# A change to a kernel

A Trainium2 kernel in raw Bass. Each change is traced through the code before it is run; then its result is given, and at the end why.

## The inputs

From the reference program:

~~~python
kernel_name = 'mk_vit_tower_d2_tok_img768_r4_b35e6d'
~~~

The reference program's inputs, by name, type and shape:

~~~text
x: float32 [16, 96, 96, 3]
L0_tok_W_proj: float32 [768, 192]
L0_tok_b_proj: float32 [192]
L0_tok_cls_token: float32 [1, 1, 192]
L0_tok_pos_embedding: float32 [37, 192]
L0_attn_ln1_g: float32 [192]
L0_attn_ln1_b: float32 [192]
L0_attn_Wq: float32 [192, 192]
L0_attn_bq: float32 [192]
L0_attn_Wk: float32 [192, 16]
L0_attn_bk: float32 [16]
L0_attn_Wv: float32 [192, 16]
L0_attn_bv: float32 [16]
L0_attn_ln2_g: float32 [192]
L0_attn_ln2_b: float32 [192]
L0_attn_Wg: float32 [192, 8]
L0_attn_bg: float32 [8]
L0_attn_W1: float32 [8, 192, 768]
L0_attn_b1: float32 [8, 768]
L0_attn_W2: float32 [8, 768, 192]
L0_attn_b2: float32 [8, 192]
L0_ffn_w1: float32 [192, 96]
L0_ffn_b1: float32 [96]
L0_ffn_w2: float32 [96, 8]
L0_ffn_b2: float32 [8]
L0_ffn_down_w: float32 [8, 192, 256]
L0_ffn_down_b: float32 [8, 256]
L0_ffn_up_w: float32 [8, 256, 192]
L0_ffn_gamma: float32 [192]
L0_ffn_beta: float32 [192]
L1_attn_w_qkv: float32 [192, 576]
L1_attn_w_proj: float32 [192, 192]
L1_attn_b_proj: float32 [192]
L1_attn_temperature: float32 [12, 1, 1]
L1_ffn_slots: float32 [64, 192]
L1_ffn_scale: float32 [64]
L1_ffn_fc1_weight: float32 [64, 192, 768]
L1_ffn_fc1_bias: float32 [64, 768]
L1_ffn_fc2_weight: float32 [64, 768, 192]
L1_ffn_fc2_bias: float32 [64, 192]
L1_ffn_norm_weight: float32 [192]
~~~

## The kernel

This version passes the check below. Parts that the changes do not touch are left out, as marked.

~~~python
from contextlib import ExitStack
import numpy as np
import concourse.bass as bass
from concourse import mybir
F32 = mybir.dt.float32
I32 = mybir.dt.int32
ALU = mybir.AluOpType
ACT = mybir.ActivationFunctionType
X = mybir.AxisListType.X
B, IMG, PATCH, CH = 16, 96, 16, 3
D = 192
KH = D // 2
S = (IMG // PATCH) ** 2 + 1
NTOK = B * S
IPT = 3
TR = IPT * S
TT = -(-B // IPT)
NPAD = TR * TT
LAST = NTOK - (TT - 1) * TR
NH = NTOK // 2
HEADS, HD = 12, 16
HH = HEADS // 2
HW = HH * S
NE = 8
FF = 768
FT = FF // 128
DZ = 256
ZT = DZ // 128
SLOTS = 64
# ... lines 30 to 36 left out
LN_EPS = 1e-5
RT = 128
NRT = (NTOK + NE * (RT - 1)) // RT
LEVELS = -(-NTOK // RT)
CONSTS = {}
# ... lines 42 to 49 left out
def constant_table():
    c = np.zeros((128, NCONST), np.float32)
    def put(name, a):
        lo, hi = CONSTS[name]
# ... lines 54 to 62 left out
    cos, sin = np.cos(ang), np.sin(ang)
# ... lines 64 to 78 left out
def bcast(ap, axis, n):
    ap = ap.unsqueeze(axis)
    shape = list(ap.shape)
    shape[axis] = n
    return ap.broadcast_to(shape)
def vit_tower(nc, w, consts, out):
    with ExitStack() as ctx:
        def sb(name, shape, dtype=F32):
            return ctx.enter_context(nc.sbuf_tensor(name, shape, dtype))
        sems = {}
        def sem(name):
            if name not in sems:
                sems[name] = ctx.enter_context(nc.semaphore(name))
            return sems[name]
        ps = ctx.enter_context(nc.psum_tensor("ps", [128, 8, 512], F32))
# ... lines 94 to 99 left out
        def carve(which, parts, n):
            lo = at[which]
            at[which] = lo + n
            assert at[which] <= QP * 3 * FF
            return (wa, wb)[which][0:parts, lo:lo + n]
# ... lines 105 to 107 left out
        downr = carve(0, KH, 2 * 2 * DZ).rearrange("p (u k f) -> p u k f", u=2, k=2)
        upr = carve(0, 128, 2 * ZT * D).rearrange("p (u j d) -> p u j d", u=2, j=ZT)
# ... lines 110 to 117 left out
        ob = carve(1, 128, 2 * D).rearrange("p (u d) -> p u d", u=2)
        at[1] = 0
        hT = carve(1, 128, (ZT + 1) * NPAD).rearrange("p (m n) -> p m n", m=ZT + 1)
        ohT = carve(1, 128, NPAD)
        xs = carve(1, RT, 2 * D).rearrange("p (u d) -> p u d", u=2)
        xk = carve(1, KH + 1, 2 * 2 * RT).rearrange("p (u k n) -> p u k n", u=2, k=2)
        hs = carve(1, RT, 2 * FF).rearrange("p (u f) -> p u f", u=2)
# ... lines 125 to 130 stand in the diff
        ntile = carve(1, TR, 3 * NE).rearrange("p (n e) -> p n e", n=3)
        below = carve(1, TR, NE * NE).rearrange("p (a b) -> p a b", a=NE)
        owner = carve(1, 1, NRT * NE).rearrange("p (t e) -> p t e", t=NRT)
# ... lines 134 to 140 stand in the diff
            lo, hi = CONSTS[name]
            return cst[0:parts, lo:hi]
        ident = const("ident")
        h = sb("h", [TR, TT, D])
# ... lines 145 to 151 stand in the diff
        nw = sb("nw", [TR, D])
        st = sb("st", [TR, TT, 6])
        mv = sb("mv", [TR, TT, 2])
        rs = sb("rs", [TR, 8])
        ve = sb("ve", [TR, 8])
        rs2 = sb("rs2", [TR, 8])
        rs3 = sb("rs3", [TR, 8])
        m6 = sb("m6", [TR, 4, TT])
        sst = sb("sst", [SLOTS, 12])
        place = sb("place", [TR, TT], I32)
        tile_expert = sb("tile_expert", [1, NRT], I32)
        xsorted = nc.dram_tensor("xsorted", (NRT * RT, D), F32).ap()
# ... lines 164 to 176 stand in the diff
                v = v.rearrange(f"p ({' '.join(names)}) -> p {' '.join(names)}", **dict(zip(names, dims)))
            return v
        posr = share(TR, D)
        addr = share(TR, D)
# ... lines 181 to 188 stand in the diff
        b2pad = share(128, D)
        w1s = share(KH, 2, KH)
# ... lines 191 to 193 left out
        downb = share(128, 2, ZT)
        gamma = share(TR, D)
        beta = share(TR, D)
        wqkv1 = share(KH, 2, 3 * D)
        wpr1 = share(KH, 2, D)
# ... lines 199 to 206 stand in the diff
        den = share(128, 2, HEADS)
        lg = share(TR, TT, NE)
# ... lines 209 to 212 left out
        used[0] = 0
# ... lines 214 to 217 left out
        hid = share(128, FF)
# ... lines 219 to 222 left out
        mxd = share(SLOTS, 2, B)
        mxc = share(TR, 2, TT)
        disp = cmT[0:SLOTS, :]
        def load(eng, dst, src, name):
            eng.dma_start(dst, src).then_inc(sem(name), 16)
# ... lines 228 to 238 left out
        N_TOK, N_ATT0, N_SMALL = 10, 6, 23
# ... lines 240 to 242 left out
        def w2_load(sp, u, e):
# ... lines 244 to 252 stand in the diff
        def fc2_load(sp, u, q, g):
            for s in (2 * q, 2 * q + 1):
                load(sp, fc2[:, u, s * FT * D:(s + 1) * FT * D], fc2d[g, s], f"ld_fc2_{u}_{q}")
# ... lines 256 to 275 left out
        def emb_out(m, n):
            return xT[:, m, 0:NTOK].rearrange("p (b s) -> p b s", s=S)[:, :, 1:S]\
# ... lines 278 to 280 left out
        def hid_out(k, par):
# ... lines 282 to 290 stand in the diff
        @block.sync
        def _(sp):
# ... lines 293 to 324 left out
            ):
                load(sp, dst, src, "ld_small")
# ... lines 327 to 330 left out
            for u in range(2):
# ... lines 332 to 338 stand in the diff
                fc1_load(sp, 0, q, 0)
# ... lines 340 to 363 left out
                load(sp, ysorted[(NRT - 2 + u) * RT:(NRT - 1 + u) * RT], ys[:, u], f"st_sorted_{u}")
# ... lines 365 to 372 stand in the diff
            replicate_v(sp)
            gather_heads(sp)
            for u in range(2):
                sp.wait_ge(sem(f"gather{u}"), 16 * PAIRS)
            for q in range(QP):
                fc2_load(sp, 1, q, 1)
            with sp.Fori(0, NG // 2 - 1) as g2:
# ... lines 380 to 391 left out
            rows = out.rearrange("b s d -> (b s) d")
# ... lines 393 to 405 left out
        def _(pe):
            idn = ident
            def mm(o, l, r, start=True, stop=True, **k):
                return pe.matmul(o, l, r, start=start, stop=stop, **k)
            def to_features(name, src):
                for j in range(TT // 2):
                    for i in range(2):
                        tt = 2 * j + i
                        pe.wait_ge(sem("rows"), TT * NORM[name] + tt + 1)
                        for c in range(2):
                            ins = pe.transpose(ps[0:KH, j, 256 * c + TR * i:256 * c + TR * i + TR],
                                               src[:, tt, KH * c:KH * c + KH], idn[0:TR, 0:TR])
                    ins.then_inc(sem("tp"), 1)
            def attention():
                def scores(j):
                    pe.wait_ge(sem("kblk"), j + 1)
                    if j >= 3:
                        pe.wait_ge(sem("s_read"), j - 2)
                    for c in range(2):
                        for i in range(2):
                            b = 2 * j + i
# ... lines 427 to 437 stand in the diff
                    for g in range(4):
# ... lines 439 to 444 stand in the diff
                        pe.wait_ge(sem("o_ready"), j - 1)
                    for g in range(4):
                        for i in range(2):
                            n = (64, S)[i]
                            ins = mm(ps[64 * i:64 * i + n, 5 + j % 2, 51 * g:51 * g + 51],
# ... lines 450 to 455 stand in the diff
                for v in range(2):
# ... lines 457 to 467 left out
                if k >= 1:
                    embed(pe, mm, k - 1)
            embed(pe, mm, KT - 1)
            pe.wait_ge(sem("emb_cols"), 4)
            for j in range(TT // 2):
                for i in range(2):
                    for c in range(2):
# ... lines 475 to 495 stand in the diff
                for k in range(2):
                    ins = mm(ps[0:TR, 6, NE * tt:NE * tt + NE], xT[:, k, TR * tt:TR * tt + TR], wg0[:, k, :],
# ... lines 498 to 501 left out
            mm(ps[0:TR, 5, 0:(TT + 1) * NE], before, oh[:].rearrange("p t e -> p (t e)"), True, False,
# ... lines 503 to 520 left out
            def tile_pair(p, last):
                for u in range(2):
# ... lines 523 to 525 left out
                    for n in range(2):
                        for k in range(2):
                            rows = KH + 1 - k
# ... lines 529 to 555 left out
            to_features("ffn", a)
            pe.wait_ge(sem("cols"), 3 * TURN["ffn"] + 3)
            for n in range(2):
                for k in range(2):
                    ins = mm(ps[0:KH, 6 + n, 0:NH], w1s[:, k, :], xT[:, k, NH * n:NH * n + NH], k == 0, k == 1)
            ins.then_inc(sem("router_mm"), 1)
            pe.wait_ge(sem("router_h"), 2)
# ... lines 563 to 580 stand in the diff
                        if tt >= 2:
                            pe.wait_ge(sem("ffn_y"), e * TT + tt)
# ... lines 583 to 591 stand in the diff
                for k in range(2):
                    ins = mm(ps[0:TR, 4 + tt // 2, D * (tt % 2):D * (tt % 2) + D], xT[:, k, TR * tt:TR * tt + TR],
# ... lines 594 to 608 left out
            for u in range(2):
                pe.wait_ge(sem(f"gather{u}"), 16 * PAIRS)
# ... lines 611 to 616 left out
            pe.wait_ge(sem("cols"), 3 * TURN["proj"] + 3)
            for tt in range(TT):
                for k in range(2):
                    ins = mm(ps[0:TR, 5 + tt // 2, D * (tt % 2):D * (tt % 2) + D], xT[:, k, TR * tt:TR * tt + TR],
# ... lines 621 to 623 left out
            to_features("tok", t)
            pe.wait_ge(sem("cols"), 3 * TURN["tok"] + 3)
# ... lines 626 to 637 stand in the diff
                ins = pe.transpose(ps[0:TR, 6, SLOTS * tt:SLOTS * tt + SLOTS], disp[:, TR * tt:TR * tt + TR],
                                   idn[0:SLOTS, 0:SLOTS])
# ... lines 640 to 655 left out
            with pe.Fori(0, NG // 2) as g2:
                for u in range(2):
# ... lines 658 to 662 left out
                    for q in range(QP):
                        pe.wait_ge(sem(f"ld_fc1_{u}_{q}"), g2 * 16 + 16)
# ... lines 665 to 676 left out
                    pe.wait_ge(sem("hid"), g * 2 + 2)
# ... lines 678 to 684 left out
                    for q in range(QP):
                        pe.wait_ge(sem(f"ld_fc2_{u}_{q}"), g2 * 32 + 32)
# ... lines 687 to 704 left out
                self.eng.wait_ge(self.sem, self.n)
# ... lines 706 to 720 stand in the diff
                                      ALU.subtract, ALU.mult).then_inc(sem("rows"), 1)
                dve.wait_ge(sem("rows"), TT * NORM[name] + TT)
            def attention():
                def before(j):
                    dve.wait_ge(sem("s_mm"), j + 1)
                    v = ps[:, j % 3, 0:HEADS * S].rearrange("p (h n) -> p h n", h=HEADS)
                    o = sc[:, j % 3, :].rearrange("p (h n) -> p h n", h=HEADS)
# ... lines 728 to 732 left out
                    dve.tensor_tensor(o, o, bcast(mx[:, j % 2, :], 2, S), ALU.subtract).then_inc(sem("s_sub"), 1)
                def after(j):
                    dve.wait_ge(sem("o_mm"), j + 1)
                    v = ps[0:101, 5 + j % 2, 0:204].rearrange("p (h d) -> p h d", h=HEADS)
                    step(dve.reciprocal(den[0:101, j % 2, :], v[:, :, HD:HD + 1].rearrange("p h o -> p (h o)")))
                    if j >= 2:
                        dve.wait_ge(sem(f"gather{j % 2}"), 32 * (j // 2))
                    dve.tensor_tensor(ob[0:101, j % 2, :].rearrange("p (h d) -> p h d", h=HEADS), v[:, :, 0:HD],
# ... lines 741 to 750 stand in the diff
            def first_max(src, mask):
                step(dve.tensor_reduce(m6[:, 0, :], src[:], X, ALU.max))
                step(dve.tensor_tensor(mask, src[:], bcast(m6[:, 0, :], 2, NE), ALU.is_equal))
                step(dve.tensor_tensor(key[:], mask, bcast(const("rev", TR), 1, TT), ALU.mult))
                step(dve.tensor_reduce(m6[:, 0, :], key[:], X, ALU.max))
                step(dve.tensor_tensor(mask, key[:], bcast(m6[:, 0, :], 2, NE), ALU.is_equal))
# ... lines 757 to 772 left out
            for j in range(TT // 2):
                dve.wait_ge(sem("emb_tp"), j + 1)
                ins = dve.tensor_tensor(h[:, 2 * j:2 * j + 2, :],
# ... lines 776 to 781 stand in the diff
            step(dve.tensor_tensor(sst[:, 8:9], sst[:, 6:7], sst[:, 6:7], ALU.mult))
# ... lines 783 to 799 stand in the diff
                    dve.wait_ge(sem("ld_att0"), 16 * N_ATT0)
                dve.tensor_tensor(qkv[:, 2 * j:2 * j + 2, :],
                                  ps[0:TR, 3 + j, 0:448].rearrange("p (i d) -> p i d", i=2),
                                  bcast(bqkv0[:], 1, 2), ALU.add).then_inc(sem("qkv0"), 1)
# ... lines 804 to 823 stand in the diff
            dve.wait_ge(sem("s0_exp"), 1)
            step(dve.tensor_scalar(s0[:, 1], s0[:, 0], float(HEADS), None, ALU.mult))
            step(dve.reciprocal(s0[:, 1], s0[:, 1]))
            step(dve.scalar_tensor_tensor(out=s0[:, 0], in0=s0[:, 0], scalar=float(HEADS), in1=s0[:, 1],
                                          op0=ALU.mult, op1=ALU.mult))
# ... lines 829 to 834 stand in the diff
            first_max(lg, oh1)
            dve.tensor_scalar(oh[:, TT - 1, :], oh[:, TT - 1, :], const("valid", TR), None, ALU.mult)\
# ... lines 837 to 839 left out
            step(dve.tensor_tensor(count, bcast(total, 2, LEVELS), bcast(const("level", TR), 1, NE), ALU.is_gt))
            step(dve.tensor_reduce(ntile[:, 0, :], count, X, ALU.add))
# ... lines 842 to 858 left out
            dve.tensor_copy(ohT[0:NE, 4 * TR:NPAD], ps[0:NE, 3, 0:2 * TR]).then_inc(sem("ohT"), 1)
# ... lines 860 to 873 left out
            def experts(name, gates):
                with dve.Fori(0, NE // 2) as e2:
                    for u in range(2):
# ... lines 877 to 881 left out
                        for tt in range(TT):
                            dve.wait_ge(sem(f"{name}_y_mm"), e * TT + (tt + 1))
                            dve.scalar_tensor_tensor(out=a[:, tt, :], in0=ps[0:TR, 4 + tt % 2, 0:D],
                                                     scalar=gcol[:, u, tt:tt + 1], in1=a[:, tt, :],
# ... lines 886 to 894 stand in the diff
            step(dve.tensor_reduce(m6[:, 0, :], lg[:], X, ALU.max))
            dve.tensor_tensor(lg[:], lg[:], bcast(m6[:, 0, :], 2, NE), ALU.subtract).then_inc(sem("router_sub"), 1)
            dve.wait_ge(sem("router_exp"), 1)
            step(dve.tensor_reduce(m6[:, 0, :], lg[:], X, ALU.add))
            step(dve.reciprocal(m6[:, 1, :], m6[:, 0, :]))
            step(dve.tensor_tensor(lg[:], lg[:], bcast(m6[:, 1, :], 2, NE), ALU.mult))
# ... lines 901 to 912 left out
            dve.tensor_tensor(gate[:], oh1, bcast(m6[:, 1, :], 2, NE), ALU.mult).then_inc(sem("ffn_y"), 1)
            step(dve.tensor_tensor(h[:], h[:], bcast(beta[:], 1, TT), ALU.add))
            experts("ffn", gate)
            stats(a).then_inc(sem("var"), 1)
            dve.wait_ge(sem("var"), VARIANCE["u"] + 1)
# ... lines 918 to 921 left out
            dve.wait_ge(sem("rstd"), ROOT["u"] + 1)
# ... lines 923 to 933 left out
            for j in range(TT // 2):
                dve.wait_ge(sem("proj_mm"), j + 1)
                ins = dve.tensor_tensor(h[:, 2 * j:2 * j + 2, :], h[:, 2 * j:2 * j + 2, :],
                                        ps[0:TR, 5 + j, 0:2 * D].rearrange("p (i d) -> p i d", i=2), ALU.add)
            step(ins)
            stats(h).then_inc(sem("var"), 1)
            dve.wait_ge(sem("var"), VARIANCE["tok0"] + 1)
            for tt in range(TT):
                dve.scalar_tensor_tensor(out=a[:, tt, :], in0=h[:, tt, :], scalar=mv[:, tt, 0:1], in1=nw[:],
# ... lines 943 to 948 stand in the diff
            dve.wait_ge(sem("rows"), TT * NORM["tok"] + TT)
            dve.wait_ge(sem("squares"), TT)
# ... lines 951 to 961 stand in the diff
                ins = dve.tensor_tensor(by_image(disp[:, NH * n:NH * n + NH]), by_image(ps[0:SLOTS, 4 + n, 0:NH]),
                                        bcast(mxd[:, 0, 8 * n:8 * n + 8], 2, S), ALU.subtract)
            ins.then_inc(sem("disp_sub"), 1)
            dve.wait_ge(sem("comb_mm"), 1)
            cps = ps[0:TR, 3, 0:TT * SLOTS].rearrange("p (t s) -> p t s", t=TT)
            step(dve.tensor_reduce(mxc[:, 0, :], cps, X, ALU.max))
            dve.tensor_tensor(comb[:], cps, bcast(mxc[:, 0, :], 2, SLOTS), ALU.subtract).then_inc(sem("comb_sub"), 1)
            dve.wait_ge(sem("disp_exp"), 1)
            dd = by_image(disp[:, 0:NTOK])
            step(dve.tensor_reduce(mxd[:, 0, :], dd, X, ALU.add))
            step(dve.reciprocal(mxd[:, 1, :], mxd[:, 0, :]))
            dve.tensor_tensor(dd, dd, bcast(mxd[:, 1, :], 2, S), ALU.mult).then_inc(sem("disp"), 1)
# ... lines 974 to 976 left out
            dve.tensor_tensor(comb[:], comb[:], bcast(mxc[:, 1, :], 2, SLOTS), ALU.mult).then_inc(sem("comb"), 1)
            dve.wait_ge(sem("disp_tp"), 1)
            dve.tensor_tensor(dmt[:], bcast(ps[0:TR, 6, 0:TT * SLOTS].rearrange("p (t s) -> p t s", t=TT), 2, IPT),
                              bcast(bcast(const("vmask", TR), 1, TT), 3, SLOTS), ALU.mult).then_inc(sem("dm"), 1)
# ... lines 981 to 998 left out
        def _(act):
            def columns(name, affine=None):
                for j in range(TT // 2):
                    act.wait_ge(sem("tp"), 3 * TURN[name] + j + 1)
                    lo, hi = 2 * TR * j, 2 * TR * j + 2 * TR
                    if affine is None:
                        act.activation(xT[:, :, lo:hi], ps[0:KH, j, :].rearrange("p (c n) -> p c n", c=2)[:, :, 0:2 * TR],
                                       ACT.Copy).then_inc(sem("cols"), 1)
# ... lines 1007 to 1010 left out
                    ins.then_inc(sem("cols"), 1)
            def attention():
                def values(j):
                    if j >= 2:
                        act.wait_ge(sem("o_mm"), j - 1)
                    for x in range(IPT):
                        ins = act.activation(
                            vblk[:, j % 2, :, 17 * x:17 * x + HD],
                            vrep[:, 2 * j:2 * j + 2, :].rearrange("p i (g n) -> p (i g) n", g=4)[:, :, HD * x:HD * x + HD],
                            ACT.Identity, scale=const("vmask", TR)[:, x:x + 1])
                    ins.then_inc(sem("vblk"), 1)
                def exps(j):
                    act.wait_ge(sem("s_sub"), j + 1)
                    act.activation(sc[:, j % 3, :], sc[:, j % 3, :], ACT.Exp, scale=HD ** -0.5).then_inc(sem("exp"), 1)
                act.wait_ge(sem("v_ones"), 1)
                act.wait_ge(sem("vrep"), 16 * 9)
                values(0)
# ... lines 1028 to 1041 stand in the diff
                    act.wait_ge(sem("patches_tp"), 2 * (k - 4) + 2)
                act.activation(rows_of(k), xin[:, 2 * k:2 * k + 2].rearrange("p r v c -> p v r c"), ACT.Copy)\
                    .then_inc(sem("patches_rows1"), 1)
                for kk in (k - 1, k):
                    act.wait_ge(sem("patches_tp"), 2 * kk + 2)
                    act.activation(patT[:, kk, 288:576], ps[0:KH, (2 * kk + 1) % 4, 0:288], ACT.Copy)\
# ... lines 1048 to 1050 left out
            for n in range(2):
                act.activation(emb_out(1, n), emb_in(1, n), ACT.Copy).then_inc(sem("emb_cols"), 1)
# ... lines 1053 to 1055 left out
            act.activation(s0[:, 0], s0[:, 0], ACT.Exp, scale=HD ** -0.5).then_inc(sem("s0_exp"), 1)
# ... lines 1057 to 1084 left out
            for n in range(2):
                act.activation(rT[:, NH * n:NH * n + NH], ps[0:KH, 6 + n, 0:NH], ACT.Gelu, bias=b1s[:, 0:1])\
# ... lines 1087 to 1089 left out
            with act.Fori(0, NE // 2) as e2:
                for u in range(2):
                    e = e2 * 2 + u
# ... lines 1093 to 1099 stand in the diff
                act.wait_ge(sem("qk1_mm"), q + 1)
                dst = (qT, kT)[q // 4]
                act.activation(dst[:, q // 2 % 2, NH * (q % 2):NH * (q % 2) + NH], ps[0:KH, q % 4, 0:NH], ACT.Copy)\
# ... lines 1103 to 1105 left out
            for tt in range(TT):
                act.wait_ge(sem("centred"), tt + 1)
# ... lines 1108 to 1113 stand in the diff
            act.activation(comb[:], comb[:], ACT.Exp).then_inc(sem("comb_exp"), 1)
            for c in range(3):
                act.wait_ge(sem("y_mm"), c + 1)
                act.activation(ycmp[64:128, c], ps[64:128, c, :].rearrange("p (b j) -> p j b", b=B), ACT.Copy)\
                    .then_inc(sem("y_copied"), 1)
            with act.Fori(0, NG) as g:
                act.wait_ge(sem("fc1_used"), g + 2)
                for n in range(2):
                    act.activation(hid[:, 384 * n:384 * n + 384], ps[:, n, 0:384], ACT.Gelu).then_inc(sem("hid"), 1)
                act.wait_ge(sem("cm_tp"), g + 2)
                act.activation(cmT[:, 3 * TR:NPAD], ps[:, 4, 0:3 * TR], ACT.Copy).then_inc(sem("cmT"), 1)
                act.wait_ge(sem("hidT_tp"), g * 2 + 2)
                for par in range(2):
                    act.activation(hid_out(1, par), hid_in(1, par), ACT.Copy).then_inc(sem("hidT"), 1)
        @block.gpsimd
        def _(pool):
# ... lines 1130 to 1135 stand in the diff
                if floor:
                    step(ins)
                    ins = pool.tensor_scalar(out_, out_, 1e5, None, ALU.min)
                ins.then_inc(sem("rstd"), 1)
            def keys():
                for j in range(B // 2):
                    if j >= 2:
                        pool.wait_ge(sem("s_mm"), j - 1)
                    for i in range(2):
                        b = 2 * j + i
                        for c in range(2):
                            ins = pool.tensor_tensor(kblk[:, j % 2, c, i, :].rearrange("p (x n) -> p x n", x=HH),
                                                     bcast(kT[:, c, S * b:S * b + S], 1, HH),
                                                     bcast(const("kmask", KH), 2, S), ALU.mult)
                    ins.then_inc(sem("kblk"), 1)
            plus = (LN_EPS, None, ALU.add)
            pool.memset(xT[:], 0.0)
            pool.memset(b2pad[:], 0.0)
            pool.memset(oh[:, TT, :], 0.0)
# ... lines 1155 to 1175 stand in the diff
            pool.wait_ge(sem("place"), 1)
            for tt in range(TT):
# ... lines 1178 to 1182 left out
            for tt in range(TT):
# ... lines 1184 to 1190 stand in the diff
            pool.tensor_copy(vblk[:].rearrange("p u n (x c) -> p (u n) x c", x=IPT)[:, :, :, HD],
# ... lines 1192 to 1206 stand in the diff
            pool.wait_ge(sem("y_copied"), 6)
            with pool.Fori(0, NG // 2) as g2:
# ... lines 1209 to 1230 left out
def kernel(**inputs):
# ... lines 1232 to 1239 left out
    table = constant_table()
# ... lines 1241 to 1246 left out
~~~

## The check

Each version is built for the chip and then run in the instruction-level simulator with its race detector on. The run must end, and the outputs must be finite and agree with the reference within bounds. A version can fail by a data race, a semaphore race, a deadlock, NaN or inf, wrong values, a read of memory that it has not written, or a refusal by the build. The simulator fills memory that was never written with NaN and refuses most reads of bytes that still belong to an earlier tile.

## Change 1, to the kernel above

~~~diff
--- before.py
+++ after.py
@@ -125,6 +125,7 @@
         hk = carve(1, 128, 2 * FT * RT).rearrange("p (u m n) -> p u m n", u=2, m=FT)
         ys = carve(1, RT, 2 * D).rearrange("p (u d) -> p u d", u=2)
         zeros = carve(1, RT, NRT // 2 * D)
+        krot, ktmp, kq = (carve(1, TR, TT * HD).rearrange("p (t d) -> p t d", t=TT) for _ in range(3))
         order = carve(1, TR, 2 * TR)
         before, ones = order[:, 0:TR], order[:, TR:2 * TR]
         count = carve(1, TR, NE * LEVELS).rearrange("p (e l) -> p e l", e=NE)
@@ -134,7 +135,7 @@
         owned = carve(1, 1, NRT)
         prow = carve(1, TR, TT * NE).rearrange("p (t e) -> p t e", t=TT)
         psum_row = carve(1, TR, TT)
-        zT = hT[:, 0:ZT, :]
+        zT = (hT[:, 0:ZT, :], hs.rearrange("p u f -> p (u f)")[:, 0:ZT * NPAD].rearrange("p (m n) -> p m n", m=ZT))
         rT = hT[0:KH, ZT, :]
         cst = sb("cst", [128, NKEEP])
         def const(name, parts=128):
@@ -145,7 +146,7 @@
         a = sb("a", [TR, TT, D])
         t = sb("t", [TR, TT, D])
         xT = sb("xT", [KH, 2, NPAD])
-        slT = sb("slT", [KH, 2, SLOTS])
+        slT = sb("slT", [KH, 2, 2 * SLOTS])
         slots = sb("slots", [SLOTS, D])
         slsc = sb("slsc", [SLOTS, 1])
         lnv = sb("lnv", [KH, 4, 2])
@@ -164,13 +165,13 @@
         ysorted = nc.dram_tensor("ysorted", (NRT * RT, D), F32).ap()
         fb1 = sb("fb1", [128, 2, FF])
         fb2 = sb("fb2", [128, 2, D])
-        shared = sb("shared", [128, 8416])
+        shared = sb("shared", [128, 8288])
         used = [0]
         def share(parts, *dims):
             n = int(np.prod(dims))
             lo = used[0]
             used[0] += n
-            assert used[0] <= 8416, used[0]
+            assert used[0] <= 8288, used[0]
             v = shared[0:parts, lo:lo + n]
             names = "abcd"[:len(dims)]
             if len(dims) > 1:
@@ -181,8 +182,6 @@
         wqkv0 = share(KH, 2, D + 2 * HD)
         bqkv0 = share(TR, D + 2 * HD)
         qkv = share(TR, TT, D + 2 * HD)
-        krot = share(TR, TT, HD)
-        ktmp = share(TR, TT, HD)
         s0 = share(TR, 2, TT, HEADS)
         wg0 = share(KH, 2, NE)
         bg0 = share(TR, NE)
@@ -199,8 +198,6 @@
         bpr1 = share(TR, D)
         temp = share(128, HEADS)
         dmask = share(128, HEADS, S)
-        rtmp = share(TR, TT, D)
-        used[0] -= TT * D
         sc = share(128, 3, HEADS * S)
         pT = share(TR, 2, 512)
         mx = share(128, 2, HEADS)
@@ -244,9 +241,10 @@
             load(sp, w2r[:, u], w2d[bass.ds(e, 1)].rearrange("o p m d -> p (o m) d"), f"ld_w2_{u}")
         def expert_of(sp, tile):
             return sp.value_load(tile_expert[0:1, bass.ds(tile, 1)], min_val=0, max_val=NE - 1)
-        def ffn_load(sp, u, e):
+        def down_load(sp, u, e):
             load(sp, downr[:, u], downd[e], f"ld_down_{u}")
             load(sp, downb[:, u], downbd[e], f"ld_down_{u}")
+        def up_load(sp, u, e):
             load(sp, upr[:, u], upd[e], f"ld_up_{u}")
         def fc1_load(sp, u, q, g):
             load(sp, fc1[:, u, q * 3 * FF:(q + 1) * 3 * FF], fc1d[g, q], f"ld_fc1_{u}_{q}")
@@ -282,9 +280,9 @@
             return hidT[:, 3 * k:3 * k + 3, par, :].rearrange("p m (q two b) -> p m q two b", q=QP, two=2)[:, :, :, par, :]
         def hid_in(k, par):
             return ps[:, 3 + k, 0:384].rearrange("p (m q two b) -> p m q two b", m=3, q=QP, two=2)[:, :, :, par, :]
-        NORM = {n: i for i, n in enumerate(("in0", "ln1", "ln2", "ffn", "ln3", "tok"))}
-        ROOT = {n: i for i, n in enumerate(("slots", "in0", "ln1", "ln2", "ffn", "u", "ln3", "tok0", "tok"))}
-        VARIANCE = {n: i for i, n in enumerate(("slots", "in0", "ln2", "ffn", "u", "ln3", "tok0"))}
+        NORM = {n: i for i, n in enumerate(("ln1", "ln2", "ffn", "ln3", "tok"))}
+        ROOT = {n: i for i, n in enumerate(("ln1", "in0", "slots", "ln2", "ffn", "u", "ln3", "tok0", "tok"))}
+        VARIANCE = {n: i for i, n in enumerate(("in0", "slots", "ln2", "ffn", "u", "ln3", "tok0"))}
         TURN = {n: i for i, n in enumerate(("ln1", "ln2", "ffn", "ln3", "proj", "tok"))}
         PAIRS = B // 2
         block = ctx.enter_context(nc.Block())
@@ -332,7 +330,8 @@
                 load(sp, xsorted[u * NRT // 2 * RT:(u + 1) * NRT // 2 * RT].rearrange("(k p) d -> p k d", p=RT),
                      zeros.rearrange("p (k d) -> p k d", d=D), f"st_sorted_{u}")
             for u in range(2):
-                ffn_load(sp, u, u)
+                down_load(sp, u, u)
+                up_load(sp, u, u)
             for u in range(2):
                 bias_load(sp, u, u)
             for q in range(QP):
@@ -365,8 +364,10 @@
             with sp.Fori(0, NE // 2 - 1) as e2:
                 for u in range(2):
                     e = e2 * 2 + u
-                    sp.wait_ge(sem("ffn_y_mm"), TT * e + TT)
-                    ffn_load(sp, u, e + 2)
+                    sp.wait_ge(sem("ffn_z"), e * 4 + 4)
+                    down_load(sp, u, e + 2)
+                    sp.wait_ge(sem("ffn_y_mm"), e * TT + TT)
+                    up_load(sp, u, e + 2)
             sp.wait_ge(sem("ffn_y_mm"), TT * NE)
             for q in range(QP):
                 fc1_load(sp, 1, q, 1)
@@ -427,11 +428,7 @@
                             ins = mm(ps[64 * i:64 * i + 64, j % 3, HW * c:HW * c + HW],
                                      qT[:, c, S * b:S * b + 64], kblk[:, j % 2, c, i, :])
                     ins.then_inc(sem("s_mm"), 1)
-                scores(0)
-                scores(1)
-                for j in range(PAIRS):
-                    if j + 2 < PAIRS:
-                        scores(j + 2)
+                def transposes(j):
                     pe.wait_ge(sem("exp"), j + 1)
                     if j >= 2:
                         pe.wait_ge(sem("pT"), j - 1)
@@ -439,6 +436,7 @@
                         ins = pe.transpose(ps[0:TR, 3 + j % 2, 128 * g:128 * g + 128],
                                            sc[:, j % 3, TR * g:TR * g + TR], idn)
                     ins.then_inc(sem("pT_mm"), 1)
+                def outputs(j):
                     pe.wait_ge(sem("pT"), j + 1)
                     pe.wait_ge(sem("vblk"), j + 1)
                     if j >= 2:
@@ -450,6 +448,15 @@
                                      pT[:, j % 2, 128 * g + 64 * i:128 * g + 64 * i + n],
                                      vblk[:, j % 2, 4 * i + g, :])
                     ins.then_inc(sem("o_mm"), 1)
+                scores(0)
+                scores(1)
+                for j in range(PAIRS + 1):
+                    if j + 2 < PAIRS:
+                        scores(j + 2)
+                    if j < PAIRS:
+                        transposes(j)
+                    if j >= 1:
+                        outputs(j - 1)
             pe.wait_ge(sem("ld_cst"), 16)
             pe.wait_ge(sem("ld_wproj"), 16)
             for k in range(KT):
@@ -475,21 +482,21 @@
                         ins = pe.transpose(ps[0:TR, j, D * i + KH * c:D * i + KH * c + KH],
                                            xT[:, c, TR * (2 * j + i):TR * (2 * j + i) + TR], idn[0:KH, 0:KH])
                 ins.then_inc(sem("emb_tp"), 1)
+            to_features("ln1", t)
+            pe.wait_ge(sem("cols"), 3 * TURN["ln1"] + 3)
+            pe.wait_ge(sem("ld_att0"), 16 * N_ATT0)
+            W3 = D + 2 * HD
+            for tt in range(TT):
+                for k in range(2):
+                    ins = mm(ps[0:TR, 3 + tt // 2, W3 * (tt % 2):W3 * (tt % 2) + W3],
+                             xT[:, k, TR * tt:TR * tt + TR], wqkv0[:, k, :], k == 0, k == 1)
+                if tt % 2:
+                    ins.then_inc(sem("qkv0_mm"), 1)
             pe.wait_ge(sem("slots_rows"), 1)
             for c in range(2):
                 ins = pe.transpose(ps[0:KH, 7, SLOTS * c:SLOTS * c + SLOTS], slots[:, KH * c:KH * c + KH],
                                    idn[0:SLOTS, 0:SLOTS])
             ins.then_inc(sem("slots_tp"), 1)
-            to_features("ln1", t)
-            pe.wait_ge(sem("cols"), 3 * TURN["ln1"] + 3)
-            pe.wait_ge(sem("ld_att0"), 16 * N_ATT0)
-            W3 = D + 2 * HD
-            for tt in range(TT):
-                for k in range(2):
-                    ins = mm(ps[0:TR, 3 + tt // 2, W3 * (tt % 2):W3 * (tt % 2) + W3],
-                             xT[:, k, TR * tt:TR * tt + TR], wqkv0[:, k, :], k == 0, k == 1)
-                if tt % 2:
-                    ins.then_inc(sem("qkv0_mm"), 1)
             to_features("ln2", t)
             pe.wait_ge(sem("cols"), 3 * TURN["ln2"] + 3)
             for tt in range(TT):
@@ -563,18 +570,21 @@
             for tt in range(TT):
                 ins = mm(ps[0:TR, 6, NE * tt:NE * tt + NE], rT[:, TR * tt:TR * tt + TR], w2s[:])
             ins.then_inc(sem("logits_mm"), 1)
-            pe.wait_ge(sem("ffn_y"), 1)
-            with pe.Fori(0, NE // 2) as e2:
+            def hidden(u, e2, after):
+                pe.wait_ge(sem(f"ld_down_{u}"), e2 * 32 + 32)
+                if after is not None:
+                    pe.wait_ge(sem("ffn_z"), after)
+                for j in range(ZT):
+                    for n in range(2):
+                        for k in range(2):
+                            ins = mm(ps[:, 2 * j + n, 0:NH], downr[:, u, k, j:DZ:ZT], xT[:, k, NH * n:NH * n + NH],
+                                     k == 0, k == 1)
+                        ins.then_inc(sem("ffn_z_mm"), 1)
+            def expert_pair(e2, last):
                 for u in range(2):
                     e = e2 * 2 + u
-                    pe.wait_ge(sem(f"ld_down_{u}"), e2 * 32 + 32)
-                    for j in range(ZT):
-                        for n in range(2):
-                            q = 2 * j + n
-                            for k in range(2):
-                                ins = mm(ps[:, q, 0:NH], downr[:, u, k, j:DZ:ZT], xT[:, k, NH * n:NH * n + NH],
-                                         k == 0, k == 1)
-                            ins.then_inc(sem("ffn_z_mm"), 1)
+                    if not (last and u):
+                        hidden(1 - u, e2 + u, e * 4 + 4)
                     pe.wait_ge(sem("ffn_z"), e * 4 + 4)
                     pe.wait_ge(sem(f"ld_up_{u}"), e2 * 16 + 16)
                     for tt in range(TT):
@@ -583,9 +593,13 @@
                         else:
                             pe.wait_ge(sem("ffn_y"), e * TT + 1)
                         for j in range(ZT):
-                            ins = mm(ps[0:TR, 4 + tt % 2, 0:D], zT[:, j, TR * tt:TR * tt + TR], upr[:, u, j, :],
+                            ins = mm(ps[0:TR, 4 + tt % 2, 0:D], zT[u][:, j, TR * tt:TR * tt + TR], upr[:, u, j, :],
                                      j == 0, j == ZT - 1)
                         ins.then_inc(sem("ffn_y_mm"), 1)
+            hidden(0, 0, None)
+            with pe.Fori(0, NE // 2 - 1) as e2:
+                expert_pair(e2, False)
+            expert_pair(NE // 2 - 1, True)
             to_features("ln3", t)
             pe.wait_ge(sem("cols"), 3 * TURN["ln3"] + 3)
             for tt in range(TT):
@@ -626,12 +640,12 @@
             pe.wait_ge(sem("slT"), 1)
             for n in range(2):
                 for k in range(2):
-                    ins = mm(ps[0:SLOTS, 4 + n, 0:NH], slT[:, k, :], xT[:, k, NH * n:NH * n + NH], k == 0, k == 1)
-            ins.then_inc(sem("disp_mm"), 1)
-            for tt in range(TT):
-                for k in range(2):
-                    ins = mm(ps[0:TR, 3, SLOTS * tt:SLOTS * tt + SLOTS], xT[:, k, TR * tt:TR * tt + TR],
-                             slT[:, k, :], k == 0, k == 1)
+                    ins = mm(ps[:, 4 + n, 0:NH], slT[:, k, :], xT[:, k, NH * n:NH * n + NH], k == 0, k == 1)
+                ins.then_inc(sem("disp_mm"), 1)
+            pe.wait_ge(sem("logits"), 2)
+            for tt in range(TT):
+                ins = pe.transpose(ps[0:TR, 3, SLOTS * tt:SLOTS * tt + SLOTS], hid[0:SLOTS, TR * tt:TR * tt + TR],
+                                   idn[0:SLOTS, 0:SLOTS])
             ins.then_inc(sem("comb_mm"), 1)
             pe.wait_ge(sem("disp"), 1)
             for tt in range(TT):
@@ -706,15 +720,16 @@
         @block.vector
         def _(dve):
             step = Steps(dve, "dve_step")
-            def stats(src):
-                for tt in range(TT):
-                    ins = dve.bn_stats(st[:, tt, :], src[:, tt, :])
-                step(ins)
+            def stats(src, done=False):
+                if not done:
+                    for tt in range(TT):
+                        ins = dve.bn_stats(st[:, tt, :], src[:, tt, :])
+                    step(ins)
                 for tt in range(TT):
                     ins = dve.bn_aggr(mv[:, tt, :], st[:, tt, :])
                 return ins
-            def normalise(name, src, dst):
-                stats(src).then_inc(sem("var"), 1)
+            def normalise(name, src, dst, done=False):
+                stats(src, done).then_inc(sem("var"), 1)
                 dve.wait_ge(sem("rstd"), ROOT[name] + 1)
                 for tt in range(TT):
                     dve.tensor_scalar(dst[:, tt, :], src[:, tt, :], mv[:, tt, 0:1], rs[:, tt:tt + 1],
@@ -741,10 +756,11 @@
                                       bcast(den[0:101, j % 2, :], 2, HD), ALU.mult).then_inc(sem("o_ready"), 1)
                 before(0)
                 before(1)
-                for j in range(PAIRS):
+                for j in range(PAIRS + 1):
                     if j + 2 < PAIRS:
                         before(j + 2)
-                    after(j)
+                    if j >= 1:
+                        after(j - 1)
                 for u in range(2):
                     dve.wait_ge(sem(f"gather{u}"), 16 * PAIRS)
             oh1 = oh[:, 0:TT, :]
@@ -776,6 +792,16 @@
                                         ps[0:TR, j, 0:2 * D].rearrange("p (i d) -> p i d", i=2),
                                         bcast(posr[:], 1, 2), ALU.add)
             step(ins)
+            stats(h).then_inc(sem("var"), 1)
+            dve.wait_ge(sem("var"), VARIANCE["in0"] + 1)
+            dve.wait_ge(sem("rstd"), ROOT["ln1"] + 1)
+            for tt in range(TT):
+                dve.tensor_scalar(t[:, tt, :], h[:, tt, :], mv[:, tt, 0:1], rs2[:, tt:tt + 1],
+                                  ALU.subtract, ALU.mult).then_inc(sem("rows"), 1)
+            dve.wait_ge(sem("rstd"), ROOT["in0"] + 1)
+            for tt in range(TT):
+                dve.tensor_scalar(a[:, tt, :], h[:, tt, :], mv[:, tt, 0:1], rs[:, tt:tt + 1],
+                                  ALU.subtract, ALU.mult)
             dve.wait_ge(sem("ld_small"), 16 * N_SMALL)
             step(dve.bn_stats(sst[:, 0:6], slots[:]))
             step(dve.bn_aggr(sst[:, 6:8], sst[:, 0:6]))
@@ -783,17 +809,6 @@
             dve.tensor_tensor(sst[:, 9:10], sst[:, 8:9], sst[:, 7:8], ALU.add).then_inc(sem("var"), 1)
             step(dve.tensor_tensor(dmask[:], bcast(const("eye"), 1, HEADS), bcast(temp[:], 2, S), ALU.mult))
             step(dve.tensor_scalar(dmask[:], dmask[:], -1.0, 1.0, ALU.mult, ALU.add))
-            dve.wait_ge(sem("rstd"), ROOT["slots"] + 1)
-            dve.tensor_scalar(slots[:], slots[:], sst[:, 10:11], slsc[:, 0:1], ALU.mult, ALU.mult)\
-                .then_inc(sem("slots_rows"), 1)
-            dve.wait_ge(sem("slots_tp"), 1)
-            dve.tensor_copy(slT[:], ps[0:KH, 7, 0:2 * SLOTS].rearrange("p (c n) -> p c n", c=2))\
-                .then_inc(sem("slT"), 1)
-            normalise("in0", h, a)
-            dve.wait_ge(sem("rstd"), ROOT["ln1"] + 1)
-            for tt in range(TT):
-                dve.tensor_scalar(t[:, tt, :], h[:, tt, :], mv[:, tt, 0:1], rs2[:, tt:tt + 1],
-                                  ALU.subtract, ALU.mult).then_inc(sem("rows"), 1)
             for j in range(TT // 2):
                 dve.wait_ge(sem("qkv0_mm"), j + 1)
                 if j == 0:
@@ -804,20 +819,20 @@
             dve.wait_ge(sem("qkv0"), TT // 2)
             def heads(ap, n):
                 return ap.rearrange("p t (h e) -> p t h e", h=n)
-            def rope(src, dst, tmp, n):
-                def table(name, lo, hi):
-                    return bcast(bcast(const(name, TR)[:, lo:hi], 1, n), 1, TT)
-                half = HD // 2
-                dve.tensor_tensor(heads(dst, n), heads(src, n), table("cos", 0, HD), ALU.mult)
-                dve.tensor_tensor(heads(tmp, n)[:, :, :, 0:half], heads(src, n)[:, :, :, half:HD],
-                                  table("sin", 0, half), ALU.mult)
-                step(dve.tensor_tensor(heads(tmp, n)[:, :, :, half:HD], heads(src, n)[:, :, :, 0:half],
-                                       table("sin", half, HD), ALU.mult))
-                return dve.tensor_tensor(dst, dst, tmp, ALU.add)
-            step(rope(qkv[:, :, 0:D], t[:], rtmp, HEADS))
-            step(rope(qkv[:, :, D:D + HD], krot[:], ktmp[:], 1))
+            half = HD // 2
+            def table(name, lo, hi):
+                return bcast(const(name, TR)[:, lo:hi], 1, TT)
+            k0 = qkv[:, :, D:D + HD]
+            dve.tensor_tensor(krot, k0, table("cos", 0, HD), ALU.mult)
+            dve.tensor_tensor(ktmp[:, :, 0:half], k0[:, :, half:HD], table("sin", 0, half), ALU.mult)
+            step(dve.tensor_tensor(ktmp[:, :, half:HD], k0[:, :, 0:half], table("sin", half, HD), ALU.mult))
+            step(dve.tensor_tensor(krot, krot, ktmp, ALU.add))
+            dve.tensor_tensor(kq, krot, table("cos", 0, HD), ALU.mult)
+            step(dve.tensor_tensor(ktmp, krot, table("sin", 0, HD), ALU.mult))
+            dve.tensor_tensor(kq[:, :, 0:half], kq[:, :, 0:half], ktmp[:, :, half:HD], ALU.add)
+            step(dve.tensor_tensor(kq[:, :, half:HD], kq[:, :, half:HD], ktmp[:, :, 0:half], ALU.add))
             q4 = heads(t[:], HEADS)
-            step(dve.tensor_tensor(q4, q4, bcast(krot[:], 2, HEADS), ALU.mult))
+            step(dve.tensor_tensor(q4, heads(qkv[:, :, 0:D], HEADS), bcast(kq, 2, HEADS), ALU.mult))
             step(dve.tensor_reduce(s0[:, 0], q4, X, ALU.add))
             step(dve.tensor_tensor(s0[:, 1], s0[:, 0], s0[:, 0], ALU.max))
             dve.tensor_tensor(s0[:, 0], s0[:, 0], s0[:, 1], ALU.subtract).then_inc(sem("s0_sub"), 1)
@@ -829,6 +844,14 @@
             step(dve.tensor_tensor(q4, bcast(s0[:, 0], 3, HD), bcast(qkv[:, :, D + HD:D + 2 * HD], 2, HEADS), ALU.mult))
             step(dve.tensor_tensor(a[:], a[:], t[:], ALU.add))
             normalise("ln2", a, t)
+            dve.wait_ge(sem("rstd"), ROOT["slots"] + 1)
+            dve.tensor_scalar(slots[:], slots[:], sst[:, 10:11], slsc[:, 0:1], ALU.mult, ALU.mult)\
+                .then_inc(sem("slots_rows"), 1)
+            dve.wait_ge(sem("slots_tp"), 1)
+            for i in range(2):
+                ins = dve.tensor_copy(slT[:, :, SLOTS * i:SLOTS * i + SLOTS],
+                                      ps[0:KH, 7, 0:2 * SLOTS].rearrange("p (c n) -> p c n", c=2))
+            ins.then_inc(sem("slT"), 1)
             dve.wait_ge(sem("gate_mm"), 1)
             step(dve.tensor_tensor(lg[:], ps[0:TR, 6, 0:TT * NE].rearrange("p (t e) -> p t e", t=TT),
                                    bcast(bg0[:], 1, TT), ALU.add))
@@ -886,9 +909,15 @@
                                                      op0=ALU.mult, op1=ALU.add).then_inc(sem(f"{name}_y"), 1)
                 dve.wait_ge(sem(f"{name}_y"), NE * TT + 1)
             step(dve.tensor_tensor(h[:], h[:], a[:], ALU.add))
-            dve.wait_ge(sem("gathered"), 16 * TT)
-            step(dve.tensor_tensor(h[:], h[:], t[:], ALU.add))
-            normalise("ffn", h, a)
+            for tt in range(TT):
+                dve.wait_ge(sem(f"gathered{tt}"), 16)
+                dve.tensor_tensor(h[:, tt, :], h[:, tt, :], t[:, tt, :], ALU.add).then_inc(sem("gather_sum"), 1)
+                if tt:
+                    dve.wait_ge(sem("gather_sum"), tt)
+                    dve.bn_stats(st[:, tt - 1, :], h[:, tt - 1, :])
+            dve.wait_ge(sem("gather_sum"), TT)
+            step(dve.bn_stats(st[:, TT - 1, :], h[:, TT - 1, :]))
+            normalise("ffn", h, a, True)
             dve.wait_ge(sem("logits_mm"), 1)
             step(dve.tensor_tensor(lg[:], ps[0:TR, 6, 0:TT * NE].rearrange("p (t e) -> p t e", t=TT),
                                    bcast(b2s[:], 1, TT), ALU.add))
@@ -943,6 +972,8 @@
                                          op0=ALU.subtract, op1=ALU.mult).then_inc(sem("centred"), 1)
             dve.wait_ge(sem("centred"), TT)
             dve.wait_ge(sem("rstd"), ROOT["tok"] + 1)
+            step(dve.scalar_tensor_tensor(out=rs3[:, 0:TT], in0=rs2[:, 0:TT], scalar=1e5, in1=m6[:, 3, :],
+                                          op0=ALU.mult, op1=ALU.min))
             for tt in range(TT):
                 dve.tensor_scalar(t[:, tt, :], a[:, tt, :], rs3[:, tt:tt + 1], None, ALU.mult)\
                     .then_inc(sem("rows"), 1)
@@ -951,11 +982,11 @@
             for tt in range(TT):
                 ins = dve.tensor_scalar(a[:, tt, :], a[:, tt, :], rs2[:, tt:tt + 1], None, ALU.mult)
             step(ins)
-            dve.wait_ge(sem("disp_mm"), 1)
             dve.wait_ge(sem("soft_zero"), 1)
             def by_image(ap):
                 return ap.rearrange("p (b s) -> p b s", s=S)
             for n in range(2):
+                dve.wait_ge(sem("disp_mm"), n + 1)
                 ins = dve.tensor_reduce(mxd[:, 0, 8 * n:8 * n + 8], by_image(ps[0:SLOTS, 4 + n, 0:NH]), X, ALU.max)
             step(ins)
             for n in range(2):
@@ -1028,14 +1059,14 @@
                 exps(0)
                 exps(1)
                 for j in range(PAIRS):
-                    if j + 1 < PAIRS:
-                        values(j + 1)
                     if j + 2 < PAIRS:
                         exps(j + 2)
                     act.wait_ge(sem("pT_mm"), j + 1)
                     if j >= 2:
                         act.wait_ge(sem("o_mm"), j - 1)
                     act.activation(pT[:, j % 2, :], ps[0:TR, 3 + j % 2, :], ACT.Copy).then_inc(sem("pT"), 1)
+                    if j + 1 < PAIRS:
+                        values(j + 1)
             for k in range(1, KT, 2):
                 act.wait_ge(sem(f"ld_x{k // 2}"), 16)
                 if k >= 4:
@@ -1093,7 +1124,7 @@
                     act.wait_ge(sem(f"ld_down_{u}"), e2 * 32 + 32)
                     for q in range(2 * ZT):
                         act.wait_ge(sem("ffn_z_mm"), e * 4 + (q + 1))
-                        act.activation(zT[:, q // 2, NH * (q % 2):NH * (q % 2) + NH], ps[:, q, 0:NH], ACT.Gelu,
+                        act.activation(zT[u][:, q // 2, NH * (q % 2):NH * (q % 2) + NH], ps[:, q, 0:NH], ACT.Gelu,
                                        bias=downb[:, u, q // 2:q // 2 + 1]).then_inc(sem("ffn_z"), 1)
             columns("ln3")
             for q in range(8):
@@ -1108,6 +1139,11 @@
                 act.activation(t[:, tt, :], a[:, tt, :], ACT.Square, accum_out=m6[:, 2, tt:tt + 1])\
                     .then_inc(sem("squares"), 1)
             columns("tok")
+            act.wait_ge(sem("soft_zero"), 1)
+            for n in range(2):
+                act.wait_ge(sem("disp_mm"), n + 1)
+                act.activation(hid[0:SLOTS, NH * n:NH * n + NH], ps[0:SLOTS, 4 + n, 0:NH], ACT.Copy)\
+                    .then_inc(sem("logits"), 1)
             act.wait_ge(sem("disp_sub"), 1)
             act.activation(disp[:, 0:NTOK], disp[:, 0:NTOK], ACT.Exp).then_inc(sem("disp_exp"), 1)
             act.wait_ge(sem("comb_sub"), 1)
@@ -1130,6 +1166,8 @@
             step = Steps(pool, "pool_step")
             def root(out_, in_, eps, name, rows=TR, n=TT, floor=False):
                 pool.wait_ge(sem("var"), VARIANCE[name] + 1)
+                if ROOT[name]:
+                    pool.wait_ge(sem("rstd"), ROOT[name])
                 half = const("mhalf", rows)[:, 0:n]
                 step(pool.tensor_scalar(ve[0:rows, 0:n], in_, *eps))
                 ins = pool.tensor_tensor(out_, ve[0:rows, 0:n], half, ALU.pow)
@@ -1155,21 +1193,15 @@
             pool.memset(fb1[:], 0.0)
             pool.memset(fb2[:], 0.0).then_inc(sem("pads_zero"), 1)
             pool.wait_ge(sem("ld_cst"), 16)
-            root(sst[:, 10:11], sst[:, 9:10], (float(D), None, ALU.mult), "slots", SLOTS, 1, True)
+            twice = (1.0 + LN_EPS, LN_EPS * LN_EPS, ALU.mult, ALU.add)
+            root(rs2[:, 0:TT], mv[:, :, 1], twice, "in0")
             root(rs[:, 0:TT], mv[:, :, 1], plus, "in0")
-            def second_root(name):
-                step(pool.tensor_tensor(ve[:, 0:TT], rs[:, 0:TT], rs[:, 0:TT], ALU.mult))
-                step(pool.tensor_tensor(ve[:, 0:TT], ve[:, 0:TT], mv[:, :, 1], ALU.mult))
-                step(pool.tensor_scalar(ve[:, 0:TT], ve[:, 0:TT], *plus))
-                step(pool.tensor_tensor(ve[:, 0:TT], ve[:, 0:TT], const("mhalf", TR)[:, 0:TT], ALU.pow))
-                return pool.tensor_tensor(rs2[:, 0:TT], rs[:, 0:TT], ve[:, 0:TT], ALU.mult)
-            pool.wait_ge(sem("rstd"), ROOT["in0"] + 1)
-            second_root("ln1").then_inc(sem("rstd"), 1)
             pool.wait_ge(sem("emb_cols"), 4)
             pool.memset(zeros, 0.0).then_inc(sem("zeros"), 1)
             pool.memset(xk[:], 1.0).then_inc(sem("xk_ones"), 1)
             pool.memset(ohT[:], 0.0)
             pool.memset(hT[:, :, NTOK:NPAD], 0.0).then_inc(sem("h_pads"), 1)
+            root(sst[:, 10:11], sst[:, 9:10], (float(D), None, ALU.mult), "slots", SLOTS, 1, True)
             root(rs[:, 0:TT], mv[:, :, 1], plus, "ln2")
             for u in range(2):
                 pool.wait_ge(sem(f"st_sorted_{u}"), 16)
@@ -1184,7 +1216,7 @@
                 n = TR if tt < TT - 1 else LAST
                 pool.indirect_dma_start(t[0:n, tt, :], None, ysorted,
                                         bass.IndirectOffsetOnAxis(ap=place[0:n, tt:tt + 1], axis=0))\
-                    .then_inc(sem("gathered"), 16)
+                    .then_inc(sem(f"gathered{tt}"), 16)
             for name in ("ffn", "u", "ln3"):
                 root(rs[:, 0:TT], mv[:, :, 1], plus, name)
             pool.memset(qT[:, :, NTOK:NPAD], 0.0).then_inc(sem("q_pads"), 1)
@@ -1192,15 +1224,11 @@
                              bcast(const("vmask", TR), 1, 16)).then_inc(sem("v_ones"), 1)
             pool.wait_ge(sem("qk1"), 8)
             keys()
-            root(rs[:, 0:TT], mv[:, :, 1], plus, "tok0")
-            pool.wait_ge(sem("rstd"), ROOT["tok0"] + 1)
-            step(second_root("tok0"))
+            root(rs2[:, 0:TT], mv[:, :, 1], twice, "tok0")
             pool.wait_ge(sem("squares"), TT)
-            step(pool.tensor_tensor(ve[:, 0:TT], rs2[:, 0:TT], rs2[:, 0:TT], ALU.mult))
-            step(pool.tensor_tensor(ve[:, 0:TT], ve[:, 0:TT], m6[:, 2, :], ALU.mult))
-            step(pool.tensor_tensor(ve[:, 0:TT], ve[:, 0:TT], const("mhalf", TR)[:, 0:TT], ALU.pow))
-            step(pool.tensor_scalar(ve[:, 0:TT], ve[:, 0:TT], 1e5, None, ALU.min))
-            pool.tensor_tensor(rs3[:, 0:TT], rs2[:, 0:TT], ve[:, 0:TT], ALU.mult).then_inc(sem("rstd"), 1)
+            pool.tensor_tensor(m6[:, 3, :], m6[:, 2, :], const("mhalf", TR)[:, 0:TT], ALU.pow)\
+                .then_inc(sem("rstd"), 1)
+            pool.memset(hid[0:SLOTS, NTOK:NPAD], 0.0)
             pool.memset(cmT[:], 0.0)
             pool.memset(hidT[:], 0.0).then_inc(sem("soft_zero"), 1)
             pool.wait_ge(sem("comb"), 1)
~~~

### Trace

1. Inventory, in diff order.
 - `krot, ktmp, kq` carved in `wb`; `krot` and `ktmp` removed from `shared`.
 - `zT` becomes a pair, its second half over `hs`.
 - `slT` doubles; `shared` shrinks from 8416 to 8288 floats; `rtmp` goes.
 - `ffn_load` is split into `down_load` and `up_load`, with new waits.
 - `NORM`, `ROOT`, `VARIANCE` are renumbered.
 - PE attention is skewed by one trip; slot transposes move after qkv0 (bank 7).
 - FFN experts are pipelined by `hidden` (banks 0-3, 4-5).
 - Dispatch matmul is 128 wide (banks 4, 5); comb comes from transposes of `hid` (bank 3), semaphore `logits`.
 - DVE: `stats(done)`, skewed `after`, reordered first norms, rope folded into `kq`, slots moved after ln2, per-tile `gathered{tt}`, `gather_sum`, `rs3` on DVE.
 - ACT: `values` moved, `zT[u]`, copies into `hid`.
 - Pool: `root` gains a wait on `rstd`; `second_root` goes; `twice` roots; `m6[:, 3]` pow; a `hid` memset.

2. Space. `slT` grows by 2*64*4 = 512 bytes per partition and `shared` shrinks by 128*4 = 512, so the SBUF total is unchanged. For the carve: `hid_in` splits 384 as 3*QP*2*16, so QP = 4 and the limit is 4*3*768 = 9216 floats. NPAD = 666, NRT = 12, LEVELS = 5. The sum is 1998 + 666 + 384 + 512 + 1536 + 1536 + 384 + 1152 + 288 + 222 + 40 + 24 + 64 + 96 + 12 + 48 + 6 = 8968. That fits. The flattened `hs` offers 1536 floats and `zT[1]` takes 1332. Legal.

3. The renumbered tables. `ROOT`: ln1 0, in0 1, slots 2, ln2 3, ffn 4, u 5, ln3 6, tok0 7, tok 8. `VARIANCE`: in0 0, slots 1, ln2 2, ffn 3, u 4, ln3 5, tok0 6. DVE issues `stats(h).then_inc(sem("var"), 1)` first, giving var 1, then the slots variance, giving var 2. The order agrees with `VARIANCE`.

4. Does the new wait in `root` match the calls? The body is now `pool.wait_ge(sem("var"), VARIANCE[name] + 1)`, then `if ROOT[name]: pool.wait_ge(sem("rstd"), ROOT[name])`, then the tensor_scalar, the pow and `ins.then_inc(sem("rstd"), 1)`. The pool program, after the memsets and `ld_cst`, runs:
 - `root(rs2[:, 0:TT], mv[:, :, 1], twice, "in0")`
 - `root(rs[:, 0:TT], mv[:, :, 1], plus, "in0")`
 Both calls pass "in0", since `VARIANCE` has no "ln1".
 First call: var >= 1 is met by DVE. Then `ROOT["in0"]` = 1 is true, so Pool waits for rstd >= 1. The increment that would take rstd from 0 to 1 is at the end of this same call, after the wait.

5. Can another line raise rstd before that? The old program made nine increments for nine names: slots, in0, ln1, ln2, ffn, u, ln3, tok0, tok, all on Pool. The new one also makes nine: two for "in0", then slots, ln2, ffn, u, ln3, tok0, and the `m6[:, 3, :]` pow for tok. A hidden extra increment elsewhere would have shifted every count of the old numbering, where slots at index 0 is waited as rstd >= 1. The printed `root` is whole and holds its only increment after the wait. Pool's queue does not pass a wait on its own stream, so rstd remains 0.

6. Who else stops? DVE waits at `dve.wait_ge(sem("rstd"), ROOT["ln1"] + 1)`, that is rstd >= 1, before the `rows` increments. PE's `to_features("ln1", t)` waits for rows >= 1. ACT's `columns("ln1")` waits on tp. Pool never reaches `zeros`, `h_pads` or `soft_zero`. The cycle closes on Pool alone.

7. For contrast, the other root calls: slots waits rstd >= 2 after two increments; ln2 waits 3 after three; tok0 waits 7 after seven. Only the first call is one too high, because it makes the "ln1" value under the name "in0".

8. Is anything earlier in time at fault? Before `stats(h)` the changed program alters no access. `bn_stats` of `h` follows `step(ins)`, and `bn_aggr` follows its own step. The added DVE wait var >= 1 orders `mv`. No new race stands before the stop.

9. Remaining places, briefly.
 - PE `outputs(j - 1)` needs pT j and vblk j. ACT makes pT(0) after exps(2), which needs s_mm 3 from `scores(2)`, issued in trip 0. The last trip j = 8 runs only `outputs(7)`. Closed.
 - DVE trip 0 does `before(2)` only; trip 8 does `after(7)`. `before(3)` needs s_mm 4, from PE trip 1, which needs `s_read` for j = 0. Closed.
 - `hidden(1, 0, 4)` needs ffn_z 4, the ACT copies of expert 0 out of banks 0-3. `zT[1]` is refilled for expert 3 only after `hidden(1, ...)`, which PE issues after the y matmuls of expert 1. TensorE completes matmuls in order, as the Trainium skill's TensorE page says, so the ffn_z_mm wait covers them.
 - `down_load` for e + 2 waits ffn_z = 4e + 4: both the PE read of `downr` and the ACT read of `downb` are over by then.
 - `twice`: rs of an already normalised row is (v(1+eps) + eps^2)^-0.5, which equals the product of the two roots. The algebra holds.
 - `kq` moves the rotation from q to k; the transposed rotation uses the swapped sin halves, as written.
 - ACT and DVE both read banks 4 and 5 after disp_mm; the Trainium skill's PSUM page says two engines' reads of one bank and quadrant collide. ACT waits `soft_zero` and disp_mm just as DVE does, and no printed line orders the two. This is a possible conflict near the end of the run, far behind the stop.

10. Weighing. The PSUM read overlap of step 9 would be met only late in the program. Pool's first `root` call blocks on a value that only it can produce, on every schedule, before the first layer norm ends. The forecast is a deadlock.

Verdict before the run: it deadlocks (chance of passing: 2 in 100).

### Result

The version deadlocked.

~~~text
DeadlockException: Deadlock detected!
simulate(): machine quiescent with 55 timeline(s) still parked — deadlock:
  core 0 I-1738: parked on SemWait { wait: SyncWait { sync_type: semaphore, id: 222, ant_name: Some("rstd"), wait_mode: sem_ge_imm, wait_value: Some(1), wait_reg: None }, receive_overhead_ns: 7 }
  core 0 I-2364: parked on SemWait { wait: SyncWait { sync_type: semaphore, id: 168, ant_name: Some("tp"), wait_mode: sem_ge_imm, wait_value: Some(1), wait_reg: None }, receive_overhead_ns: 8 }
[cut]
~~~

## Trying a fix

Step 4 of the trace found this: the parked `rstd` wait for 1 is the one it derives for the first `root` call, and the parked `tp` wait for 1 is step 6's `columns("ln1")`. The repair must pair variance "in0" with root "ln1" and keep the second call's wait.

~~~diff
--- before.py
+++ after.py
@@ -284,4 +284,5 @@
         ROOT = {n: i for i, n in enumerate(("ln1", "in0", "slots", "ln2", "ffn", "u", "ln3", "tok0", "tok"))}
         VARIANCE = {n: i for i, n in enumerate(("in0", "slots", "ln2", "ffn", "u", "ln3", "tok0"))}
+        VARIANCE["ln1"] = VARIANCE["in0"]
         TURN = {n: i for i, n in enumerate(("ln1", "ln2", "ffn", "ln3", "proj", "tok"))}
         PAIRS = B // 2
@@ -1195,5 +1196,5 @@
             pool.wait_ge(sem("ld_cst"), 16)
             twice = (1.0 + LN_EPS, LN_EPS * LN_EPS, ALU.mult, ALU.add)
-            root(rs2[:, 0:TT], mv[:, :, 1], twice, "in0")
+            root(rs2[:, 0:TT], mv[:, :, 1], twice, "ln1")
             root(rs[:, 0:TT], mv[:, :, 1], plus, "in0")
             pool.wait_ge(sem("emb_cols"), 4)
~~~

The first call now waits only for `var` 1, since `ROOT["ln1"]` is 0, and raises `rstd` to 1. The second waits for that 1, which also protects `ve`, and raises it to 2; the later counts already fit. No space or increment is added. What remains is a fault that the early stop hid: left-out users of the moved `order` area, or the two readers of banks 4 and 5. The printed orders of both attention and FFN close, so a pass is likely. Chance of passing: 82 in 100.

The patched version failed with a data race.

~~~text
PsumBankConflict: PSUM bank conflict (core 0): Activation READ(ps) and the earlier DVE READ(ps) both use PSUM bank 4, partitions 0-31, and nothing orders them: the earlier instruction is DVE instruction #363 and engine Activation is only synchronized with DVE instructions through #356. Two engines may not access one 2048-byte PSUM bank within the same 32-partition quadrant at the same time, reads included and whether or not their bytes overlap (here partitions 0-63 on DVE and 0-63 on Activation): the bank is one single-ported RAM per partition and the hardware does not arbitrate. On trn2 the NEFF runs to completion and NRT reports TRAINIUM_NC_ERROR_TYPE_PSUM_COLLISION (NRT_EXEC_COMPLETED_WITH_ERR, code 1004), a colliding read can return corrupted data and a colliding Activation or DVE write is mostly dropped; measured for every pairing of a PE write, an Activation read or write and a DVE read or write in one block, clean across quadrants and across banks. Order the two with a semaphore wait, or put them on different banks. (neuron-cc's scheduler fences such pairs, in a pass concourse
~~~

### A second try, on top of the first

The run shows the first fault gone; the second one, which the deadlock hid, is the possible conflict of step 9. The message names an Activation read and the earlier DVE read, #363, both on bank 4, partitions 0-63. These fit ACT's copy from `ps[0:SLOTS, 4 + n, 0:NH]` into `hid` and DVE's `tensor_reduce` of the same slice. Change 1 added the copy. Both engines start on `disp_mm` at `n + 1` after `soft_zero`, so nothing orders them. Bank 5 has the same slip at `n` = 1, and the later DVE `subtract` reads both banks again. A repair can put one reader of each bank behind the other. ACT already raises `logits` as each copy completes, so letting DVE wait on it bank by bank covers every one of these reads and needs no new semaphore.

~~~diff
--- before.py
+++ after.py
@@ -988,5 +988,5 @@
                 return ap.rearrange("p (b s) -> p b s", s=S)
             for n in range(2):
-                dve.wait_ge(sem("disp_mm"), n + 1)
+                dve.wait_ge(sem("logits"), n + 1)
                 ins = dve.tensor_reduce(mxd[:, 0, 8 * n:8 * n + 8], by_image(ps[0:SLOTS, 4 + n, 0:NH]), X, ALU.max)
             step(ins)
~~~

`logits` at `n + 1` follows ACT's own wait for `disp_mm` at `n + 1`, so DVE still comes after the matmuls, and its bank 4 read can only overlap ACT's bank 5 read. The subtract follows `logits` 2. ACT's copies need `columns("tok")`, `soft_zero` and `disp_mm`, none of which waits for a later DVE line, so no cycle forms. The remaining risk is a later fault around `hid`, the comb transposes or left-out lines, or wrong values. Chance of passing: 86 in 100.

The patched version passed the check.

The last run confirms that both faults are gone under the check; the patched version was not run on a chip. The patch is a cure: one reader now follows the other on each bank. Same-bank overlap goes, and none of the change. The first try ties the parked `rstd` wait to the first `root` call, but the message names no engine, and DVE's `ROOT["ln1"] + 1` is 1 too.

## Why change 1 failed

A wait must not need an increment that only later instructions of its own queue give; the code decides this. The passing kernel before the change had no `rstd` wait inside `root`, and its first call named "slots". A chip would hang too: the Trainium skill's page on debugging hangs lists unsatisfiable semaphore waits as a cause.

The second rule is that of the Trainium skill's PSUM page: two engines may not access one bank within the same 32-partition quadrant at once, reads included, so the two have to be ordered, for example with a semaphore wait, or put on different banks or quadrants. Where two such reads overlap on a chip, the run ends with a collision error, and the colliding reads mostly get wrong data. Before the change DVE alone read banks 4 and 5 there, since the comb logits came from their own matmuls into bank 3. The copies into `hid` brought in the second reader.

The trace in hindsight. The forecast was right. Step 4 decided it, by evaluating `ROOT["in0"]` = 1 in the first call, and step 6 followed the stop to `rows` and `tp`, which fits the message. The numbers recount: the carve is 8968 of 9216 floats, and the later `root` waits of 2, 3 and 7 follow that many increments. Step 5 rested partly on left-out lines for other increments of `rstd`; the message, with a wait for 1 still parked, settles that.

Step 9 named the second fault, ACT and DVE both reading banks 4 and 5, and step 10 rightly placed it behind the stop. The first try's run reported it as soon as the deadlock was gone. The patched version orders the two readers by `logits`.

To carry over. When a helper gains a wait computed from a name, evaluate it for each call, above all the first, against the increments made before that call; two tables indexed by one name can need different names. A conflict noted behind a deadlock still has to be mended: two engines that start on one semaphore are not ordered, even if both only read the bank.
